# A change to a kernel

A Trainium2 kernel in raw Bass. Each change is traced through the code before it is run; then its result is given, and at the end why.

## The inputs

The reference program's inputs, by name, type and shape:

~~~text
x: float32 [8, 56, 128]
ctx_1024: float32 [8, 1500, 128]
L0_xattn_sa_ln_g: float32 [128]
L0_xattn_sa_ln_b: float32 [128]
L0_xattn_sa_in_w: float32 [384, 128]
L0_xattn_sa_in_b: float32 [384]
L0_xattn_sa_out_w: float32 [128, 128]
L0_xattn_sa_out_b: float32 [128]
L0_xattn_ca_q_ln_g: float32 [128]
L0_xattn_ca_q_ln_b: float32 [128]
L0_xattn_ca_kv_ln_g: float32 [128]
L0_xattn_ca_kv_ln_b: float32 [128]
L0_xattn_ca_in_w: float32 [384, 128]
L0_xattn_ca_in_b: float32 [384]
L0_xattn_ca_out_w: float32 [128, 128]
L0_xattn_ca_out_b: float32 [128]
L0_xattn_moe_ln_g: float32 [128]
L0_xattn_moe_ln_b: float32 [128]
L0_xattn_router_w: float32 [8, 128]
L0_xattn_router_b: float32 [8]
L0_xattn_e_fc1_w: float32 [8, 512, 128]
L0_xattn_e_fc1_b: float32 [8, 512]
L0_xattn_e_fc2_w: float32 [8, 128, 512]
L0_xattn_e_fc2_b: float32 [8, 128]
L1_xattn_Wq: float32 [128, 128]
L1_xattn_bq: float32 [128]
L1_xattn_Wk: float32 [128, 128]
L1_xattn_bk: float32 [128]
L1_xattn_Wv: float32 [128, 128]
L1_xattn_bv: float32 [128]
L1_xattn_Wo: float32 [128, 128]
L1_xattn_bo: float32 [128]
L1_xattn_ln_gamma: float32 [128]
L1_xattn_ln_beta: float32 [128]
~~~

## The kernel

This version passes the check below. Parts that the changes do not touch are left out, as marked.

~~~python
from contextlib import ExitStack
import numpy as np
import concourse.bass as bass
from concourse import mybir
ALU = mybir.AluOpType
ACT = mybir.ActivationFunctionType
AX = mybir.AxisListType
F32 = mybir.dt.float32
BF16 = mybir.dt.bfloat16
B, L, D, T = 8, 56, 128, 1500
H, DH = 16, 8
E, DFF = 8, 512
EPS = 1e-5
N = B * L
TT, TP = 4, 112
PAIRS = H // 2
PR = 2 * DH
K_PART = (0, 0, 0, 1, 1, 2)
Q_PART = (0, 1, 2, 0, 1, 0)
TERMS = len(K_PART)
SROWS = TERMS * PR
MROWS = 2
KROWS = SROWS + MROWS
PC = 2 * L
KC = 125
NCH = T // KC
STEPS = NCH
HSTEP = STEPS // 2
TPAD = KC * (NCH - 1) + 128
THIRD = T // 3
CPT = NCH // 3
VW = 9
VCOLS = 160
SCALE = float(DH) ** -0.5
TILES = PAIRS * 3
CPE = DFF // D
FC1_AHEAD = 2
CHUNKS = E * CPE
HT, HN = TT // 2, N // 2
PTB = 4
WB = 3
N_LN = 5
RB0, TRI0 = 3 * D, 3 * D + E
K_STEP, V_STEP, BACK_STEP, FORTH_STEP, CTX_STEP = 0, 4, 7, 11, STEPS - 3
Q2_STEP, Q1_STEP = 1, 10
START_TILES = 18
def spread_tiles(own, per):
    tiles = [(0, j) for j in range(TILES - own, TILES)] + [(1, j) for j in range(TILES)]
    assert sum(per) == len(tiles)
    return [tiles[sum(per[:k]):sum(per[:k + 1])] for k in range(STEPS)]
STEP_TILES = spread_tiles(0, (3, 3, 3, 2, 2, 2, 2, 2, 1, 1, 2, 1))
OWN_MX_STEP, NEXT_MX_STEP = 1, 6
FIRST_TILES = spread_tiles(TILES - START_TILES, (3, 3, 3, 3, 2, 2, 3, 3, 2, 2, 2, 2))
FIRST_OWN_MX_STEP, FIRST_NEXT_MX_STEP = 3, 8
OUT_AT, LN_AT, ROUTER_AT, GATES_AT, B2_AT = (5, 10), (6, 10), (6, 11), (7, 9), (7, 11)
LN5_AT, Q2_AT = (1, 9), (1, 10)
START_NORM, START_LN, START_Q, START_SPLIT = 2, 5, 8, (9, 13, 14)
SPLIT2_AT = ((1, 11), (2, 4), (2, 5))
TERNARY_AT = ((4, 5), (4, 6), (4, 7), (4, 9), (4, 10), (4, 11), (5, 4), (5, 5), (5, 6), (5, 7), (5, 9))
TAIL_BACK, TAIL_FORTH, TAIL_OUT, TAIL_LN, TAIL_ROUTER, TAIL_GATES, TAIL_B2 = 1, 3, 5, 9, 11, 18, 20
TAIL_EXP, V0_PLACE = 15, 10
V0_LN, V0_Q, V0_MAX = 4, 6, 21
V0_TILES = {i: ((2 * (i - 13), 2 * (i - 13) + 1) if i < 19 else (i - 7,)) for i in range(13, CHUNKS - 1)}
SA_STEPS = B + 4
SA_PIECES = {1: (("t", 0, 0), ("t", 0, 1)), 2: (("t", 0, 2),), 3: (("k", 0, 0),), 4: (("k", 0, 1),),
             5: (("k", 0, 2),), 6: (("out", 0, 0),), 7: (("t", 1, 0), ("ln", 0, 0)), 8: (("-", 0, 0), ("q", 0, 0)),
             9: (("-", 0, 0), ("t", 1, 1)), 10: (("t", 1, 2),)}
class Unit:
    def __init__(self, s, it, c):
        self.s, self.it, self.c = s, it, c
        self.par = c % 2
        self.u = c if it is None else it * 2 + c
    def __add__(self, d):
        return Unit(self.s, self.it, self.c + d)
    def exists(self):
        return 0 <= self.c < B
    def later(self, d):
        g = B * self.s + self.c + d
        return Unit(g // B, None, g % B) if g < 2 * B else None
    def first(self):
        return self.s == 0 and self.c == 0
    def tiles(self, k):
        if not (self + 1).exists():
            return []
        return FIRST_TILES[k] if self.first() else STEP_TILES[k]
    def mx_steps(self):
        return (FIRST_OWN_MX_STEP, FIRST_NEXT_MX_STEP) if self.first() else (OWN_MX_STEP, NEXT_MX_STEP)
    def count(self, per, off):
        base = (B * self.s + self.c) * per + off
        return base if self.it is None else self.it * (2 * per) + base
    def pass_par_count(self, per, off):
        base = self.c // 2 * per + off
        return base if self.it is None else self.it * per + base
    def par_count(self, per, off):
        base = (B // 2 * self.s + self.c // 2) * per + off
        return base if self.it is None else self.it * per + base
def wait(eng, sem, value):
    if not isinstance(value, int) or value > 0:
        eng.wait_ge(sem, value)
def run_windows(s, window):
    for u in range(B):
        window(Unit(s, None, u))
PARTS = (range(0, 1), range(1, TT), range(0, HT), range(HT, TT), range(0, HT), range(HT, TT))
def token_tiles(n):
    return PARTS[n - 1] if n else range(TT)
def token_slice(ts):
    return slice(ts[0], ts[-1] + 1)
def token_cols(ts):
    return slice(TP * ts[0], TP * (ts[-1] + 1))
def build_kernel(nc, x_in, ctx_in, ctxT_in, watt_in, vec_in, rows_in, rwT_in, w1T_in, w2T_in, b2_in,
                 ident_in, mask_in, out):
    with ExitStack() as ctx:
        def sb(name, shape, dt=F32):
            return ctx.enter_context(nc.sbuf_tensor(name, shape, dt))
        def sem(name):
            return ctx.enter_context(nc.semaphore(name))
        ST = ctx.enter_context(nc.psum_tensor("ST", [128, 2, 2, 512], F32))
        SM = ctx.enter_context(nc.psum_tensor("SM", [128, 2, 512], F32))
        PO = ctx.enter_context(nc.psum_tensor("PO", [128, 512], F32))
        MI = ctx.enter_context(nc.psum_tensor("MI", [128, 512], F32))
        MX = [ST[0:MROWS * 4, k % 2, 0, 4 * PC:4 * PC + L].bitcast(BF16) for k in (NEXT_MX_STEP, OWN_MX_STEP)]
        MX_APART = MI[0:MROWS * 4, 0:L].bitcast(BF16)
        OT = ST[:, FORTH_STEP % 2, 1, 4 * PC:4 * PC + L]
        ident = sb("ident", [128, 128])
        identb = sb("identb", [128, 128], BF16)
        vec = sb("vec", [128, 3 * WB + 2 * N_LN + E * CPE])
        rows = sb("rows", [TP, 3 * D + E + E * E])
        watt = sb("watt", [128, 3, 4, 128])
        rwT = sb("rwT", [128, E])
        b2 = sb("b2", [E, 128])
        xt = sb("xt", [TP, TT, D])
        xn = sb("xn", [TP, TT, D])
        hT = sb("hT", [128, N])
        xstat = sb("xstat", [TP, TT, 6])
        xmv = sb("xmv", [TP, TT, 2])
        xvar = sb("xvar", [TP, TT])
        xrstd = sb("xrstd", [TP, TT])
        half_neg = sb("half_neg", [128, 16])
        euler = sb("euler", [TP, TT, E])
        ones_rows = sb("ones_rows", [MROWS, TPAD], BF16)
        ones_row = sb("ones_row", [1, TP])
        qf = sb("qf", [128, N])
        qr = sb("qr", [128, N])
        qsplit = sb("qsplit", [128, 3, N], BF16)
        qall = sb("qall", [SROWS, PAIRS, N], BF16)
        qst = [sb(f"qst{i}", [KROWS, PAIRS, PC], BF16) for i in range(2)]
        kf = sb("kf", [128, T])
        kr = sb("kr", [128, T])
        ksplit = [sb(f"ksplit{i}", [128, 3, T], BF16) for i in range(2)]
        kst = [sb(f"kst{i}", [KROWS, PAIRS, TPAD], BF16) for i in range(2)]
        cxs = sb("cxs", [128, 2 * NCH * D])
        cx = [cxs[0:KC, NCH * D * i:NCH * D * (i + 1)].rearrange("p (c d) -> p c d", d=D) for i in range(2)]
        cstat = sb("cstat", [KC, NCH, 6])
        cmv = [sb(f"cmv{i}", [KC, NCH, 2]) for i in range(2)]
        cvar = [sb(f"cvar{i}", [KC, NCH]) for i in range(2)]
        crstd = [sb(f"crstd{i}", [KC, NCH]) for i in range(2)]
        xT = [sb(f"xT{i}", [128, T]) for i in range(2)]
        vaug = [sb(f"vaug{i}", [KC, NCH, VCOLS]) for i in range(2)]
        pts = sb("pts", [128, PTB * 2 * 4 * PC])
        PT = pts[:].rearrange("p (b c n) -> p b c n", b=PTB, c=2)
        po = sb("po", [128, 2 * PC])
        on = sb("on", [L, 2, H, DH])
        rden = sb("rden", [L, H])
        attnT = sb("attnT", [128, N])
        mxp = sb("mxp", [PC, PAIRS, 3])
        nmx = sb("nmx", [PC, 4])
        mparts = sb("mparts", [PC, MROWS, 4], BF16)
        mrow = sb("mrow", [MROWS * 4, 2, PC], BF16)
        mask = sb("mask", [128, H + 2])
        member = sb("member", [SROWS, 2])
        q_sa, k_sa = qf, qr
        qbd = sb("qbd", [128, 2, H, L])
        p_sa = sb("p_sa", [PC, 2, PAIRS, L])
# ... lines 174 to 194 left out
        K_BANKS = (ST[:, 0, 0], ST[:, 0, 1], MI)
        def tile_bank(j, banks):
            if j % banks < banks - 2:
                return ST[0:PC, 1, j % banks, 0:THIRD]
            return SM[0:PC, j % 2, 0:THIRD]
        def bias_q(layer):
            return vec[:, WB * layer:WB * layer + 1]
        def bias_k(layer):
            return vec[:, WB * layer + 1:WB * layer + 2]
        def bias_v(layer):
            return vec[:, WB * layer + 2:WB * layer + 3]
        def ln_vec(n, which):
            at = 3 * WB + 2 * n + which
            return vec[:, at:at + 1]
        LN_SA, LN_CAQ, LN_CAKV, LN_MOE, LN_L1 = range(N_LN)
        X_LN = (LN_SA, LN_CAQ, LN_CAQ, LN_MOE, LN_MOE, LN_L1, LN_L1)
        Q_TILES = (PARTS[0], PARTS[1], PARTS[4], PARTS[5])
        Q_LN = (1, 2, 5, 6)
# ... lines 213 to 225 left out
        qall_loaded = sem("qall_loaded")
        op_full, x_added = sem("op_full"), sem("x_added")
        sa_qp_full, sa_q, sa_kp_full, sa_k, sa_qbd, sa_vp_full, sa_v_evac, sa_sm_full, sa_max, sa_sub = (
            sem("sa_qp_full"), sem("sa_q"), sem("sa_kp_full"), sem("sa_k"), sem("sa_qbd"), sem("sa_vp_full"),
            sem("sa_v_evac"), sem("sa_sm_full"), sem("sa_max"), sem("sa_sub"))
        sa_exp, sa_tp_full, sa_pt, sa_pv, sa_po, sa_pot, sa_rden, sa_norm, sa_ont, sa_att = (
            sem("sa_exp"), sem("sa_tp_full"), sem("sa_pt"), sem("sa_pv"), sem("sa_po"), sem("sa_pot"),
            sem("sa_rden"), sem("sa_norm"), sem("sa_ont"), sem("sa_att"))
        wabs_ready, gam_full, gam_ready, thr_ready, tern1, tern2, tern3, wq_ready = (
            sem("wabs_ready"), sem("gam_full"), sem("gam_ready"), sem("thr_ready"), sem("tern1"), sem("tern2"),
            sem("tern3"), sem("wq_ready"))
        cstat_ready, cmv_ready, cvar_ready, crstd_ready, cn_ready = (
            sem("cstat_ready"), sem("cmv_ready"), sem("cvar_ready"), sem("crstd_ready"), sem("cn_ready"))
        xt_full, xt_evac, kp_full, k_evac, kr_done, k2_done, k3_done, vp_full, v_evac = (
            sem("xt_full"), sem("xt_evac"), sem("kp_full"), sem("k_evac"), sem("kr_done"), sem("k2_done"),
            sem("k3_done"), sem("vp_full"), sem("v_evac"))
        kst_loaded = [[sem(f"kst_loaded{h}{p}") for p in range(2)] for h in range(2)]
        qst_ready, sm_full, sm_red, nmx_ready, m1_ready, mparts_ready, mx_full, mx_evac = (
            sem("qst_ready"), sem("sm_full"), sem("sm_red"), sem("nmx_ready"), sem("m1_ready"),
            sem("mparts_ready"), sem("mx_full"), sem("mx_evac"))
        q_placed = [[sem(f"q_placed{h}{p}") for p in range(2)] for h in range(2)]
        shift_loaded = [[sem(f"shift_loaded{h}{p}") for p in range(2)] for h in range(2)]
        st_full, exp_done, pv_done, po_evac, pot_full, rden_ready, norm_done, ont_full, ont_evac = (
            sem("st_full"), sem("exp_done"), sem("pv_done"), sem("po_evac"), sem("pot_full"),
            sem("rden_ready"), sem("norm_done"), sem("ont_full"), sem("ont_evac"))
        rt_full, lg_ready, cmp_ready, rank_ready, gexp_in, gexp_done, gate_step, gates_ready = (
            sem("rt_full"), sem("lg_ready"), sem("cmp_ready"), sem("rank_ready"),
            sem("gexp_in"), sem("gexp_done"), sem("gate_step"), sem("gates_ready"))
        gt_full, gT_ready, b2_full, b2_added = sem("gt_full"), sem("gT_ready"), sem("b2_full"), sem("b2_added")
        fc1_full, gelu_done, fc2_step, expert_added = (
            sem("fc1_full"), sem("gelu_done"), sem("fc2_step"), sem("expert_added"))
        stored = sem("stored")
        block = ctx.enter_context(nc.Block())
        @block.sync
        def _(sp):
            sp.dma_start(xt[:], x_in.rearrange("(t p) d -> p t d", p=TP)).then_inc(ld_x, 16)
            sp.dma_start(ident[:], ident_in).then_inc(ld_x, 16)
            sp.dma_start(vec[:], vec_in).then_inc(ld_vec, 16)
            sp.dma_start(watt[:], watt_in.rearrange("l w i o -> i l w o")).then_inc(ld_w, 16)
            def load_ctx(n):
                if n.it is not None or n.c >= 2:
                    sp.wait_ge(xt_full, (n + -2).count(3, 3))
                src = ctx_in[bass.ds(n.u, 1)].rearrange("a (p c) d -> (a p) c d", c=NCH)
                sp.dma_start(cx[n.par][:], src).then_inc(ld_ctx[n.par], 16)
            def load_xT(n):
                sp.wait_ge(vp_full, (n + -2).count(3, 3))
                src = ctxT_in[bass.ds(n.u, 1)].rearrange("a d t -> (a d) t")
                sp.dma_start(xT[n.par][:], src).then_inc(ld_xT[n.par], 16)
            sp.dma_start(mask[:], mask_in).then_inc(ld_mask, 16)
            load_ctx(Unit(0, None, 0))
            load_ctx(Unit(0, None, 1))
            sp.dma_start(rows[:], rows_in.partition_broadcast(TP)).then_inc(ld_rows, 16)
            sp.dma_start(rwT[:], rwT_in).then_inc(ld_rows, 16)
            sp.dma_start(b2[:], b2_in).then_inc(ld_rows, 16)
            for hh in range(2):
                sp.dma_start(member[hh * DH * TERMS:(hh + 1) * DH * TERMS],
                             mask_in[hh * DH, H:H + 2].partition_broadcast(DH * TERMS)).then_inc(ld_member, 16)
            def load_expert(e):
                w1 = w1T_in[bass.ds(e, 1)].rearrange("a i f -> (a i) f")
                w2 = w2T_in[bass.ds(e, 1)].rearrange("a f c d -> (a f) c d")
                sp.dma_start(w1s[e], w1).then_inc(ld_exp[e], 16)
                sp.dma_start(w2s[e], w2).then_inc(ld_exp[e], 16)
            def load_qall(n):
                cols = token_cols(Q_TILES[n])
                for part, ready in enumerate((q1_ready, q2_ready, q3_ready)):
                    sp.wait_ge(ready, n + 1)
                    for t in range(TERMS):
                        if Q_PART[t] == part:
                            sp.dma_start(qall[t:SROWS:TERMS, :, cols], qsplit[:, part, cols]
                                         ).then_inc(qall_loaded, 16)
            sp.wait_ge(padded, 1)
            for stack in kst:
                width = stack.shape[2]
                sp.dma_start(stack[SROWS:KROWS], ones_rows[:, 0:width].unsqueeze(1).broadcast_to(
                    [MROWS, PAIRS, width])).then_inc(ld_ones, 16)
            def restack(n, half):
                split = n.count(3, 3)
                if n.s or n.it is not None or n.c >= 2:
                    sp.wait_ge(st_full, (n + -2).count(STEPS, HSTEP * (half + 1)))
                sp.wait_ge(k3_done, split)
                for t in range(TERMS):
                    sp.dma_start(kst[n.par][t:SROWS:TERMS, 4 * half:4 * half + 4, 0:T],
                                 ksplit[n.par][64 * half:64 * half + 64, K_PART[t], :]
                                 ).then_inc(kst_loaded[half][n.par], 16)
            def place(n, half):
                if n.s == 0 and n.c in (1, 2):
                    sp.wait_ge(qall_loaded, 16 * TERMS * n.c)
                if n.s == 1 and n.c in (1, B // 2):
                    sp.wait_ge(qall_loaded, 16 * TERMS * (3 + n.c // (B // 2)))
                if n.s or n.c >= 2:
                    sp.wait_ge(st_full, (n + -2).count(STEPS, HSTEP * (half + 1)))
                pairs = slice(4 * half, 4 * half + 4)
                for hh in range(2):
                    rows_of = slice(hh * DH * TERMS, (hh + 1) * DH * TERMS)
                    sp.dma_start(qst[n.par][rows_of, pairs, L * hh:L * (hh + 1)],
                                 qall[rows_of, pairs, L * n.c:L * (n.c + 1)]).then_inc(q_placed[half][n.par], 16)
            def window(n):
                nxt, k_unit, xT_unit = n.later(1), n.later(2), n.later(3)
                if (n + 1).exists() and not (n.s == 1 and n.c == 0):
                    place(n + 1, 1)
                    restack(n + 1, 1)
                if n.s == 0 and n.c == B - 1:
                    restack(nxt, 1)
                if n.s == 1 and n.c == 2:
                    load_qall(3)
                if n.s == 0 and (n + 4).exists():
                    load_ctx(n + 4)
                if (n + 2).exists():
                    place(n + 2, 0)
                if k_unit is not None:
                    restack(k_unit, 0)
                if xT_unit is not None and xT_unit.s == 1:
                    load_xT(xT_unit)
                if n.s == 0 and n.c in (3, 4):
                    load_expert(n.c - 3)
                if n.s == 0 and n.c >= 5:
                    sp.wait_ge(xt_full, Unit(0, None, B - 1).count(3, 3))
                    load_expert(n.c - 3)
            u0, u1 = Unit(0, None, 0), Unit(0, None, 1)
            load_ctx(Unit(0, None, 2))
            load_ctx(Unit(0, None, 3))
            restack(u0, 0)
            restack(u0, 1)
            load_qall(0)
            place(u1, 0)
            restack(u1, 0)
            load_qall(1)
            run_windows(0, window)
            v0 = Unit(1, None, 0)
            restack(v0 + 1, 1)
            sp.wait_ge(pv_done, Unit(0, None, B - 1).count(STEPS, STEPS))
            for e in range(5, E):
                load_expert(e)
            load_qall(2)
            place(v0 + 1, 0)
            place(v0 + 1, 1)
            run_windows(1, window)
            rows_out = out.rearrange("(t p) d -> p t d", p=TP)
            for h in range(2):
                sp.wait_ge(x_added, 5 + h)
                sp.dma_start(rows_out[:, HT * h:HT * (h + 1)], xt[:, HT * h:HT * (h + 1)]).then_inc(stored, 16)
            sp.wait_ge(stored, 32)
        @block.gpsimd
        def _(pool):
            nc.gpsimd.memset(half_neg[:], -0.5)
            nc.gpsimd.memset(euler[:], float(np.e))
            nc.gpsimd.memset(mean_w[:], 1.0 / (D * D))
            nc.gpsimd.memset(ones_rows[:], 1.0)
            nc.gpsimd.memset(ones_row[:], 1.0)
            for s in range(2):
                nc.gpsimd.memset(qst[s][0:SROWS], 0.0)
                last = nc.gpsimd.memset(kst[s][0:SROWS, :, T:TPAD], 0.0)
            last.then_inc(padded, 1)
            def spread_q(b):
                pool.wait_ge(sa_q, 1)
                wait(pool, sa_sm_full, b - 1)
                nc.gpsimd.tensor_tensor(
                    qbd[:, b % 2], q_sa[:, L * b:L * (b + 1)].unsqueeze(1).broadcast_to([128, H, L]),
                    mask[:, 0:H].unsqueeze(2).broadcast_to([128, H, L]), ALU.mult).then_inc(sa_qbd, 1)
            def token_rstd(n):
                pool.wait_ge(xvar_ready, n + 1)
                t = token_slice(token_tiles(n))
                nc.gpsimd.tensor_tensor(xrstd[:, t], xvar[:, t], half_neg[0:TP, t], ALU.pow).then_inc(xrstd_ready, 1)
            def ctx_rstd(n):
                pool.wait_ge(cvar_ready, n.count(1, 1))
                nc.gpsimd.tensor_tensor(crstd[n.par][:], cvar[n.par][:], half_neg[0:KC, 0:NCH], ALU.pow).then_inc(crstd_ready, 1)
            def ctx_normalise(n, thirds=range(3)):
                pool.wait_ge(crstd_ready, n.count(1, 1))
                for i in thirds:
                    for c in range(CPT * i, CPT * (i + 1)):
                        last = nc.gpsimd.tensor_scalar(cx[n.par][:, c], cx[n.par][:, c], cmv[n.par][:, c, 0:1],
                                                       crstd[n.par][:, c:c + 1], ALU.subtract, ALU.mult)
                    last.then_inc(cn_ready, 1)
            def k_rest(n, i):
                wait(pool, k3_done, n.count(3, i - 2))
                pool.wait_ge(k_evac, n.count(6, 2 * i + 2))
                c = slice(THIRD * i, THIRD * (i + 1))
                nc.gpsimd.tensor_tensor(kr[:, c], kf[:, c], ksplit[n.par][:, 0, c], ALU.subtract).then_inc(kr_done, 1)
            def k_third_part(n, i):
                pool.wait_ge(k2_done, n.count(3, i + 1))
                c = slice(THIRD * i, THIRD * (i + 1))
                nc.gpsimd.tensor_tensor(ksplit[n.par][:, 2, c], kr[:, c], ksplit[n.par][:, 1, c],
                                        ALU.subtract).then_inc(k3_done, 1)
            def gates_exp(h):
                pool.wait_ge(gexp_in, h + 1)
                t = slice(HT * h, HT * (h + 1))
                nc.gpsimd.tensor_tensor(gates[:, t], euler[:, t], lg[:, t], ALU.pow).then_inc(gexp_done, 1)
            def k_parts(n, ln_unit, between=None):
                k_rest(n, 0)
                k_rest(n, 1)
                if between is not None:
                    between()
                k_third_part(n, 0)
                k_rest(n, 2)
                k_third_part(n, 1)
                k_third_part(n, 2)
                if ln_unit is not None:
                    ctx_rstd(ln_unit)
            def window(n):
                k_unit = n.later(2)
                if n.s == 0 and n.c == B - 1:
                    k_parts(k_unit, None, lambda: gates_exp(0))
                elif k_unit is not None:
                    k_parts(k_unit, None)
                if n.first():
                    ctx_rstd(n + 3)
                if n.s == 0 and (n + 3).exists():
                    ctx_normalise(n + 3)
                if n.s == 0 and (n + 4).exists():
                    ctx_rstd(n + 4)
                if n.s == 0 and n.c == 5:
                    token_rstd(3)
                if n.s == 1 and n.c == 0:
                    token_rstd(6)
            pool.wait_ge(padded, 1)
            token_rstd(0)
            u0, u1 = Unit(0, None, 0), Unit(0, None, 1)
            pool.wait_ge(ld_mask, 16)
            spread_q(0)
            spread_q(1)
            for i in range(SA_STEPS):
                if i + 2 < B:
                    spread_q(i + 2)
                if i == 0:
                    ctx_rstd(u0)
                if i == 3:
                    ctx_rstd(u1)
                if i == 7:
                    token_rstd(1)
                if i == 8:
                    ctx_rstd(u0 + 2)
                if i in (4, 5, 6):
                    ctx_normalise(u1, (i - 4,))
                if i in (9, 10):
                    ctx_normalise(u0 + 2, (i - 9,))
                for kind, unit, third in SA_PIECES.get(i - 1, ()):
                    if kind == "k":
                        k_rest(u0, third)
                for kind, unit, third in SA_PIECES.get(i - 3, ()):
                    if kind == "k":
                        k_third_part(u0, third)
            token_rstd(2)
            k_parts(u1, None, lambda: ctx_normalise(u0 + 2, (2,)))
            run_windows(0, window)
            token_rstd(4)
# ... lines 471 to 474 left out
        def _(act):
            def evac_sa_v():
                for i in range(2):
                    act.wait_ge(sa_vp_full, i + 1)
                    if i == 0:
                        act.wait_ge(v_ones, 1)
                    dst = vaug_sa[:, 4 * i:4 * i + 4, 0:H * VW].rearrange("k b (h c) -> k b h c", c=VW)[:, :, :, 0:DH]
                    nc.scalar.activation(dst, ST[0:L, 0, i].rearrange("k (b h c) -> k b h c", b=4, c=DH),
                                         ACT.Copy).then_inc(sa_v_evac, 1)
            def evac_xT(n, thirds=range(3)):
                for i in thirds:
                    act.wait_ge(xt_full, n.count(3, i + 1))
                    if i == 0 and (n.it is not None or n.c >= 2):
                        act.wait_ge(vp_full, (n + -2).count(3, 3))
                    nc.scalar.activation(xT[n.par][:, THIRD * i:THIRD * (i + 1)], MI[:, 0:THIRD], ACT.Identity,
                                         bias=ln_vec(LN_CAKV, 1), scale=ln_vec(LN_CAKV, 0)).then_inc(xt_evac, 1)
# ... lines 491 to 511 left out
            def evac_mx(n, half):
                act.wait_ge(mx_full, n.count(2, half + 1))
                prev = n + -1
                if n.s or n.it is not None or n.c >= 1:
                    act.wait_ge(shift_loaded[half][prev.par], prev.par_count(16, 16))
                bank = MX_APART if n.s == 1 and n.c == 0 and half == 0 else MX[half]
                nc.scalar.activation(mrow[:, half, :], bank, ACT.Copy
                                     ).then_inc(mx_evac, 1)
            def shift(n, half):
                act.wait_ge(mx_evac, n.count(2, half + 1))
                act.dma_start(qst[n.par][SROWS:KROWS, 4 * half:4 * half + 4, 0:PC], mrow[:, half, :]
                              ).then_inc(shift_loaded[half][n.par], 16)
            def exp_step(n, k):
                act.wait_ge(st_full, n.count(STEPS, k + 1))
                wait(act, pv_done, n.count(STEPS, k + 1 - PTB))
                nc.scalar.activation(PT[:, k % PTB], ST[:, k % 2, :, 0:4 * PC], ACT.Exp, scale=SCALE
                                     ).then_inc(exp_done, 1)
            def evac_po(n):
                act.wait_ge(pv_done, n.count(STEPS, STEPS))
                nc.scalar.activation(po[:], PO[:, 0:2 * PC], ACT.Copy).then_inc(po_evac, 1)
            def evac_on(n, bank=OT):
                act.wait_ge(ld_vec, 16)
                act.wait_ge(ont_full, n.count(1, 1))
                nc.scalar.activation(attnT[:, bass.ds(n.u * L, L)], bank, ACT.Identity,
                                     bias=bias_v(n.s + 1)).then_inc(ont_evac, 1)
# ... lines 537 to 558 left out
            def start_pass():
                first = Unit(0, None, 0)
                for i in range(3):
                    evac_v(first, i)
                evac_xT(first + 2, (0, 1))
                evac_mx(first, 0)
                shift(first, 0)
                evac_xT(first + 2, (2,))
# ... lines 567 to 571 left out
            evac_sa_v()
            u0, u1 = Unit(0, None, 0), Unit(0, None, 1)
            def evac_piece(kind, unit, third):
                n = Unit(0, None, unit)
                if kind == "t":
                    evac_xT(n, (third,))
                if kind == "k":
                    evac_k(n, third)
# ... lines 580 to 606 left out
            run_windows(0, window)
            last, v0 = Unit(0, None, B - 1), Unit(1, None, 0)
            def gelu(h, i):
                g = CHUNKS * h + i
                act.wait_ge(fc1_full, g + 1)
                wait(act, fc2_step, g + 1 - CPE)
                nc.scalar.activation(h1[:, i % CPE], ST[:, 0, i % 2, 0:HN], ACT.Gelu,
                                     bias=vec[:, B1_AT + i:B1_AT + i + 1]).then_inc(gelu_done, 1)
# ... lines 615 to 627 left out
            run_windows(1, window)
            evac_po(Unit(1, None, B - 1))
            evac_on(Unit(1, None, B - 1))
        @block.vector
        def _(dve):
            def token_stats(n):
                if n == 0:
                    dve.wait_ge(ld_x, 32)
                elif n >= 5:
                    dve.wait_ge(expert_added, E * (n - 4))
                else:
                    dve.wait_ge(x_added, n)
                ts = token_tiles(n)
                for t in ts:
                    last = nc.vector.bn_stats(xstat[:, t], xt[:, t])
                last.then_inc(xstat_ready, 1)
                dve.wait_ge(xstat_ready, n + 1)
                for t in ts:
                    last = nc.vector.bn_aggr(xmv[:, t], xstat[:, t])
                last.then_inc(xmv_ready, 1)
                dve.wait_ge(xmv_ready, n + 1)
                nc.vector.tensor_scalar(xvar[:, ts[0]:ts[-1] + 1], xmv[:, ts[0]:ts[-1] + 1, 1], EPS, None, ALU.add
                                        ).then_inc(xvar_ready, 1)
            def token_normalise(n):
                dve.wait_ge(xrstd_ready, n + 1)
                for t in token_tiles(n):
                    last = nc.vector.tensor_scalar(xn[:, t], xt[:, t], xmv[:, t, 0:1], xrstd[:, t:t + 1],
                                                   ALU.subtract, ALU.mult)
                last.then_inc(xn_ready, 1)
            def token_gain(n):
                dve.wait_ge(lnt_full, n + 1)
                if n == 0:
                    dve.wait_ge(ld_vec, 16)
                cols = token_cols(token_tiles(n))
                src = (SM[:, 0] if n == 0 else MI)[:, 0:cols.stop - cols.start]
                nc.vector.tensor_scalar(hT[:, cols], src, ln_vec(X_LN[n], 0), ln_vec(X_LN[n], 1),
                                        ALU.mult, ALU.add).then_inc(hT_ready, 1)
            def split_q(n, parts=range(3)):
# ... lines 666 to 679 left out
                if 2 in parts:
                    dve.wait_ge(q2_ready, n + 1)
                    nc.vector.tensor_tensor(qsplit[:, 2, c], qr[:, c], qsplit[:, 1, c], ALU.subtract
                                            ).then_inc(q3_ready, 1)
            def ctx_stats(n, chunks):
                if chunks[0] == 0:
                    dve.wait_ge(ld_ctx[n.par], n.par_count(16, 16))
                for c in chunks:
                    last = nc.vector.bn_stats(cstat[:, c], cx[n.par][:, c])
                if chunks[-1] == NCH - 1:
                    last.then_inc(cstat_ready, 1)
            def ctx_aggregate(n):
                for c in range(NCH):
                    last = nc.vector.bn_aggr(cmv[n.par][:, c], cstat[:, c])
                last.then_inc(cmv_ready, 1)
                dve.wait_ge(cmv_ready, n.count(1, 1))
                nc.vector.tensor_scalar(cvar[n.par][:], cmv[n.par][:, :, 1], EPS, None, ALU.add).then_inc(cvar_ready, 1)
            def ctx_normalise(n, thirds=range(3)):
                dve.wait_ge(crstd_ready, n.count(1, 1))
                for i in thirds:
                    for c in range(CPT * i, CPT * (i + 1)):
                        last = nc.vector.tensor_scalar(cx[n.par][:, c], cx[n.par][:, c], cmv[n.par][:, c, 0:1],
                                                       crstd[n.par][:, c:c + 1], ALU.subtract, ALU.mult)
                    last.then_inc(cn_ready, 1)
            def k_second_part(n, i):
                dve.wait_ge(kr_done, n.count(3, i + 1))
                c = slice(THIRD * i, THIRD * (i + 1))
                nc.vector.tensor_copy(ksplit[n.par][:, 1, c], kr[:, c]).then_inc(k2_done, 1)
            def reduce_tile(n, j, banks=2):
                dve.wait_ge(sm_full, n.count(TILES, j + 1))
                nc.vector.tensor_reduce(mxp[:, j // 3, j % 3:j % 3 + 1], tile_bank(j, banks), AX.X,
                                        ALU.max).then_inc(sm_red, 1)
            def max_parts(n, half):
                dve.wait_ge(sm_red, n.count(TILES, TILES // 2 * (half + 1)))
                nc.vector.tensor_reduce(nmx[:], mxp[:, 4 * half:4 * half + 4], AX.X, ALU.max, negate=True
                                        ).then_inc(nmx_ready, 1)
                wait(dve, mx_full, n.count(2, half))
                dve.wait_ge(nmx_ready, n.count(2, half + 1))
                nc.vector.tensor_copy(mparts[:, 0], nmx[:]).then_inc(m1_ready, 1)
                dve.wait_ge(m1_ready, n.count(2, half + 1))
                nc.vector.tensor_tensor(mparts[:, 1], nmx[:], mparts[:, 0], ALU.subtract).then_inc(mparts_ready, 1)
            def place_q(n, half):
                if half == 0:
                    dve.wait_ge(qall_loaded, 16 * TERMS * (2 * n.s + 1))
                    dve.wait_ge(ld_member, 32)
                if n.s:
                    dve.wait_ge(st_full, (n + -2).count(STEPS, HSTEP * (half + 1)))
                pairs = slice(4 * half, 4 * half + 4)
                for hh in range(2):
                    last = nc.vector.tensor_scalar(
                        qst[n.par][0:SROWS, pairs, L * hh:L * (hh + 1)], qall[:, pairs, bass.ds(n.u * L, L)],
                        member[:, hh:hh + 1], None, ALU.mult)
                last.then_inc(qst_ready, 1)
            def normalise(back, full, rden_sem, done, full_at, rden_at, par):
                dve.wait_ge(full, full_at)
                heads = back[0:L, 0:H * VW].rearrange("q (h x) -> q h x", x=VW)
                nc.vector.reciprocal(rden[:], heads[:, :, DH]).then_inc(rden_sem, 1)
                dve.wait_ge(rden_sem, rden_at)
                nc.vector.tensor_tensor(on[:, par], heads[:, :, 0:DH],
                                        rden[:].unsqueeze(2).broadcast_to([L, H, DH]), ALU.mult).then_inc(done, 1)
            def normalise_unit(n):
                normalise(MI, pot_full, rden_ready, norm_done, n.count(1, 1), n.count(1, 1), n.par)
            def add_projection(n):
                dve.wait_ge(op_full, n + 1)
                t = token_slice(PARTS[n])
                width = D * (t.stop - t.start)
                bank = PO if n % 2 else MI
                nc.vector.tensor_tensor(xt[:, t], xt[:, t], bank[0:TP, 0:width].rearrange("p (t d) -> p t d", d=D),
                                        ALU.add).then_inc(x_added, 1)
# ... lines 749 to 787 left out
            def copy_gates(h):
                dve.wait_ge(gt_full, h + 1)
                nc.vector.tensor_copy(gT[:, HN * h:HN * (h + 1)], MI[0:E, 0:HN]).then_inc(gT_ready, 1)
            def add_b2(h):
                t = slice(HT * h, HT * (h + 1))
                dve.wait_ge(b2_full, h + 1)
                nc.vector.tensor_tensor(xt[:, t], xt[:, t], MI[0:TP, 0:HT * D].rearrange("p (t d) -> p t d", d=D),
                                        ALU.add).then_inc(b2_added, 1)
# ... lines 796 to 827 left out
                    dve.wait_ge(tern3, 4)
                    nc.vector.tensor_tensor(watt[:, 2], watt[:, 2], wt[:, 1], ALU.add).then_inc(wq_ready, 1)
            def window(n):
                nxt, k_unit = n + 1, n.later(2)
                ln_unit = n + 4 if n.s == 0 and (n + 4).exists() else None
                if not nxt.exists():
                    max_parts(n, 1)
                for k in range(STEPS):
                    tiles = n.tiles(k)
                    if tiles:
                        reduce_tile(n + tiles[0][0], tiles[0][1])
                        if k == 0 and not n.first():
                            max_parts(n, 1)
                    if k == BACK_STEP + 1 and (n + -1).exists():
                        normalise_unit(n + -1)
                    if nxt.exists():
                        for ahead, j in tiles[1:]:
                            reduce_tile(n + ahead, j)
                            if not ahead and j == TILES - 1:
                                max_parts(n, 1)
                        if (1, TILES // 2 - 1) in tiles:
                            max_parts(nxt, 0)
                    if 0 <= k - K_STEP - 1 < 3 and k_unit is not None:
                        k_second_part(k_unit, k - K_STEP - 1)
                    if n.s == 0 and (n.c, k) in TERNARY_AT:
                        ternary_weights(TERNARY_AT.index((n.c, k)))
                    if n.s == 0 and (n.c, k) == OUT_AT:
                        add_projection(2)
                    if n.s == 0 and (n.c, k) == (5, 11):
                        token_stats(3)
                    if n.s == 0 and (n.c, k) == (6, 9):
                        token_normalise(3)
                    if n.s == 0 and (n.c, k) == LN_AT:
                        token_gain(3)
                    if n.s == 0 and (n.c, k) == (7, 0):
                        router_ranks(0)
                    if n.s == 0 and (n.c, k) == (7, 5):
                        router_gates(0)
                    if n.s == 0 and (n.c, k) == GATES_AT:
                        copy_gates(0)
                    if n.s == 1 and (n.c, k) == (0, 9):
                        token_stats(6)
                    if n.s == 1 and (n.c, k) == (0, 11):
                        token_normalise(6)
                    if n.s == 1 and (n.c, k) == LN5_AT:
                        token_gain(6)
                    if n.s == 1 and (n.c, k) in SPLIT2_AT:
                        split_q(3, (SPLIT2_AT.index((n.c, k)),))
                    if n.s == 1 and (n.c, k) == OUT_AT:
                        add_projection(4)
                    if n.first() and k == 3:
                        ctx_stats(n + 3, range(6, NCH))
                    if n.first() and k == 4:
                        dve.wait_ge(cstat_ready, (n + 3).count(1, 1))
                        ctx_aggregate(n + 3)
                    if ln_unit is not None:
                        if k in (5, 6, 7, 8):
                            ctx_stats(ln_unit, range(3 * (k - 5), 3 * (k - 4)))
                        if k == 10:
                            dve.wait_ge(cstat_ready, ln_unit.count(1, 1))
                            ctx_aggregate(ln_unit)
            every = range(NCH)
            u0, u1 = Unit(0, None, 0), Unit(0, None, 1)
            nc.vector.memset(vaug_sa[:], 1.0).then_inc(v_ones, 1)
            token_stats(0)
            token_normalise(0)
            token_gain(0)
            for buf in vaug:
                last = nc.vector.memset(buf[:], 1.0)
            last.then_inc(v_ones, 1)
            dve.wait_ge(ld_mask, 16)
            dve.wait_ge(sa_qp_full, 1)
            nc.vector.tensor_scalar(q_sa[:], MI[:, 0:N], bias_q(0), None, ALU.add).then_inc(sa_q, 1)
            ctx_stats(u0, every)
            dve.wait_ge(cstat_ready, u0.count(1, 1))
            ctx_aggregate(u0)
            nc.vector.tensor_reduce(wabs[:], watt[:, 2], AX.X, ALU.add, apply_absolute_value=True
                                    ).then_inc(wabs_ready, 1)
            for i in range(SA_STEPS):
                if i < B:
                    dve.wait_ge(sa_sm_full, i + 1)
                    wait(dve, sa_sub, i)
                    scores = SM[0:PC, 0, 0:N].rearrange("q (p k) -> q p k", p=PAIRS)
                    nc.vector.tensor_reduce(nmx_sa[:], scores, AX.X, ALU.max, negate=True).then_inc(sa_max, 1)
                    dve.wait_ge(sa_max, i + 1)
                    wait(dve, sa_tp_full, i - 1)
                    nc.vector.tensor_tensor(p_sa[:, i % 2], scores,
                                            nmx_sa[:].unsqueeze(2).broadcast_to([PC, PAIRS, L]), ALU.add
                                            ).then_inc(sa_sub, 1)
                if i == 6:
                    add_projection(0)
                    token_stats(1)
                if i == 7:
                    token_normalise(1)
                if i == 8:
                    token_gain(1)
                if i == 9:
                    split_q(0)
                if 0 <= i - 3 < B:
                    normalise(SM[:, 1], sa_pot, sa_rden, sa_norm, i - 2, i - 2, (i - 3) % 2)
                for kind, unit, third in SA_PIECES.get(i - 2, ()):
                    if kind == "k":
                        k_second_part(u0, third)
                if i == 0:
                    dve.wait_ge(gam_full, 1)
                    nc.vector.tensor_copy(gam[:], MI[:, 0:4]).then_inc(gam_ready, 1)
                    ctx_normalise(u0, (0, 1))
                if i == 1:
                    ctx_normalise(u0, (2,))
                    ctx_stats(u1, every)
                if i == 2:
                    dve.wait_ge(cstat_ready, u1.count(1, 1))
                    ctx_aggregate(u1)
                if i == 6:
                    ctx_stats(u0 + 2, every)
                if i == 7:
                    dve.wait_ge(cstat_ready, (u0 + 2).count(1, 1))
                    ctx_aggregate(u0 + 2)
            add_projection(1)
            token_stats(2)
            ctx_stats(u0 + 3, range(6))
            first = u0
            place_q(first, 0)
            place_q(first, 1)
            for j in range(START_TILES):
                reduce_tile(first, j, banks=4)
                if j == START_NORM:
                    token_normalise(2)
                if j == START_LN:
                    token_gain(2)
                if j in START_SPLIT:
                    split_q(1, (START_SPLIT.index(j),))
                if j in (0, 4, 7):
                    k_second_part(first + 1, (0, 4, 7).index(j))
                if j == TILES // 2 - 1:
                    max_parts(first, 0)
            run_windows(0, window)
            add_b2(0)
            v0 = Unit(1, None, 0)
            for i in range(CHUNKS):
                if i == TAIL_BACK:
                    normalise_unit(Unit(0, None, B - 1))
                if i == TAIL_OUT:
                    add_projection(3)
                    token_stats(4)
                    token_normalise(4)
                if i == TAIL_LN:
                    token_gain(4)
                if i == TAIL_ROUTER:
                    router_ranks(1)
                if i == TAIL_EXP:
                    router_gates(1)
                if i == TAIL_GATES:
                    copy_gates(1)
                if i == TAIL_B2:
                    add_b2(1)
                if i % CPE == CPE - 1:
                    add_expert(0, i // CPE)
            token_stats(5)
            token_normalise(5)
            for i in range(CHUNKS):
                if i == V0_LN:
                    token_gain(5)
                if i == V0_Q:
                    split_q(2)
                if i == V0_PLACE:
                    place_q(v0, 0)
                    place_q(v0, 1)
                for j in V0_TILES.get(i, ()):
                    reduce_tile(v0, j)
                    if j == TILES // 2 - 1:
                        max_parts(v0, 0)
                if i % CPE == CPE - 1:
                    add_expert(1, i // CPE)
            run_windows(1, window)
            normalise_unit(Unit(1, None, B - 1))
            add_projection(5)
        @block.tensor
        def _(pe):
            mm = nc.tensor.matmul
            def misc_free(prev):
                if prev is not None:
                    pe.wait_ge(*prev)
            def transpose_tokens(n, prev=None):
                misc_free(prev)
                pe.wait_ge(xn_ready, n + 1)
                for i, t in enumerate(token_tiles(n)):
                    bank = SM[:, 0] if n == 0 else MI
                    last = nc.tensor.transpose(bank[:, TP * i:TP * (i + 1)], xn[:, t], ident[0:TP, 0:TP])
                last.then_inc(lnt_full, 1)
                return hT_ready, n + 1
            def project_q(n, prev):
                misc_free(prev)
                pe.wait_ge(hT_ready, Q_LN[n] + 1)
                c = token_cols(Q_TILES[n])
                mm(MI[:, 0:c.stop - c.start], watt[:, n // 2 + 1, 0], hT[:, c], start=True, stop=True
                   ).then_inc(qp_full, 1)
                return qf_ready, n + 1
            def project_out(n, done, prev=None):
                misc_free(prev)
                pe.wait_ge(*done)
                layer = n // 2
                bank = PO if n % 2 else MI
                for i, t in enumerate(PARTS[n]):
                    tile = bank[0:TP, D * i:D * (i + 1)]
                    mm(tile, attnT[:, TP * t:TP * (t + 1)], watt[:, layer, 3], start=True, stop=False)
                    last = mm(tile, ones_row[:], rows[0:1, D * layer:D * (layer + 1)], start=False, stop=True)
                last.then_inc(op_full, 1)
                return x_added, n + 1
            def router(h, prev):
                misc_free(prev)
                pe.wait_ge(hT_ready, 4 + h)
                for t in range(HT):
                    at = HN * h + TP * t
                    last = mm(MI[0:TP, E * t:E * (t + 1)], hT[:, at:at + TP], rwT[:], start=True, stop=True)
                last.then_inc(rt_full, 1)
                return lg_ready, h + 1
            def transpose_gates(h, prev):
                misc_free(prev)
                pe.wait_ge(gates_ready, h + 1)
                for t in range(HT):
                    last = nc.tensor.transpose(MI[0:E, TP * t:TP * (t + 1)], gates[:, HT * h + t], ident[0:TP, 0:TP])
                last.then_inc(gt_full, 1)
                return gT_ready, h + 1
            def project_b2(h, prev):
                misc_free(prev)
                for t in range(HT):
                    at = HN * h + TP * t
                    last = mm(MI[0:TP, D * t:D * (t + 1)], gT[:, at:at + TP], b2[:], start=True, stop=True)
                last.then_inc(b2_full, 1)
                return b2_added, h + 1
            def transpose_ctx(n, i, prev):
                misc_free(prev)
                pe.wait_ge(cn_ready, n.count(3, i + 1))
                for c in range(CPT):
                    last = nc.tensor.transpose(MI[:, KC * c:KC * (c + 1)], cx[n.par][:, CPT * i + c],
                                               ident[0:KC, 0:KC])
                last.then_inc(xt_full, 1)
                return xt_evac, n.count(3, i + 1)
            def project_k(n, i, prev, bank=MI):
                misc_free(prev)
                if n.s == 0:
                    pe.wait_ge(xt_evac, n.count(3, i + 1))
                else:
                    pe.wait_ge(ld_xT[n.par], n.pass_par_count(16, 16))
                mm(bank[:, 0:THIRD], watt[:, n.s + 1, 1], xT[n.par][:, THIRD * i:THIRD * (i + 1)],
                   start=True, stop=True).then_inc(kp_full, 1)
                return k_evac, n.count(6, 2 * i + 2)
            def project_v(n, i, prev):
                misc_free(prev)
                if i == 0 and n.s == 0:
                    pe.wait_ge(xt_evac, n.count(3, 3))
                for c in range(CPT):
                    at = KC * (CPT * i + c)
                    last = mm(MI[0:KC, D * c:D * (c + 1)], xT[n.par][:, at:at + KC], watt[:, n.s + 1, 2],
                              start=True, stop=True)
                last.then_inc(vp_full, 1)
                return v_evac, n.count(3, i + 1)
            def project_k_apart(n, prev):
                for i in range(3):
                    last = project_k(n, i, prev, K_BANKS[i])
                return last
            def transpose_max(n, half):
                if n.first() and half == 0:
                    pe.wait_ge(identb_ready, 1)
                pe.wait_ge(mparts_ready, n.count(2, half + 1))
                bank = MX_APART if n.s == 1 and n.c == 0 and half == 0 else MX[half]
                nc.tensor.transpose(bank, mparts[:].rearrange("q m p -> q (m p)"),
                                    identb[0:PC, 0:PC]).then_inc(mx_full, 1)
            def transpose_po(back):
                rows_of = ident[:].rearrange("k (p x) -> k p x", x=32)
                for half in range(2):
                    for hh in range(2):
                        at = 4 * VW * (2 * half + hh)
                        last = mm(back[0:L, at:at + 4 * VW], po[:, PC * half + L * hh:PC * half + L * (hh + 1)],
                                  rows_of[:, :, VW * hh:VW * (hh + 1)], start=True, stop=True,
                                  skip_group_check=True)
                return last
            def output_back(n, prev):
                misc_free(prev)
                pe.wait_ge(po_evac, n.count(1, 1))
                transpose_po(MI).then_inc(pot_full, 1)
                return norm_done, n.count(1, 1)
            def output_forth(n, bank=OT):
                pe.wait_ge(norm_done, n.count(1, 1))
                mm(bank, on[:, n.par].rearrange("q h d -> q (h d)"), ident[0:L, 0:L], start=True, stop=True
                   ).then_inc(ont_full, 1)
# ... lines 1115 to 1132 left out
            def q_here(n, half):
                if n.c == 0:
                    pe.wait_ge(qst_ready, 2 * n.s + half + 1)
                else:
                    pe.wait_ge(q_placed[half][n.par], 32 * (n.s * (3 + n.par) + n.c // 2 + n.par))
            def max_tile(n, j, banks=2):
                if j == 0:
                    q_here(n, 0)
                    pe.wait_ge(kst_loaded[0][n.par], n.par_count(16 * TERMS, 16 * TERMS))
                if j == TILES // 2:
                    q_here(n, 1)
                    pe.wait_ge(kst_loaded[1][n.par], n.par_count(16 * TERMS, 16 * TERMS))
                wait(pe, sm_red, n.count(TILES, j + 1 - banks))
                at = THIRD * (j % 3)
                mm(tile_bank(j, banks), qst[n.par][0:SROWS, j // 3], kst[n.par][0:SROWS, j // 3, at:at + THIRD],
                   start=True, stop=True).then_inc(sm_full, 1)
# ... lines 1149 to 1206 left out
            def run_pass(s, prev):
                for c in range(B):
                    prev = window(Unit(s, None, c), prev)
                return prev
            u0, u1 = Unit(0, None, 0), Unit(0, None, 1)
            pe.wait_ge(ld_x, 32)
            transpose_tokens(0)
# ... lines 1214 to 1228 left out
            def piece(kind, unit, third, prev):
                n = Unit(0, None, unit)
                if kind == "t":
                    return transpose_ctx(n, third, prev)
# ... lines 1233 to 1298 left out
            pe.wait_ge(ld_ones, 32)
            prev = project_v(u0, 0, prev)
            for j in range(START_TILES):
                max_tile(u0, j, banks=4)
                if j in (0, 2):
                    prev = project_v(u0, j // 2 + 1, prev)
                if j == START_LN - 1:
                    prev = transpose_tokens(2, prev)
                if j == START_Q - 1:
                    prev = project_q(1, prev)
                if j in (10, 13, 16):
                    prev = transpose_ctx(u0 + 2, (10, 13, 16).index(j), prev)
                if j == TILES // 2 + 3:
                    transpose_max(u0, 0)
            prev = run_pass(0, prev)
            last, v0 = Unit(0, None, B - 1), Unit(1, None, 0)
            def fc1(h, i):
                g = CHUNKS * h + i
# ... lines 1317 to 1374 left out
            prev = run_pass(1, prev)
            last = Unit(1, None, B - 1)
            values(last, STEPS - 2)
            values(last, STEPS - 1)
# ... lines 1379 to 1381 left out
def _orders():
    n = np.arange(D)
    q_order = (n % PAIRS) * PR + n // PAIRS
    k_order = ((n // 64) * 4 + n % 4) * PR + n % 64 // 4
    half, member, pair, dim = n // 64, n // 32 % 2, n // 8 % 4, n % 8
    o_order = (8 * half + 2 * pair + member) * DH + dim
    return q_order, k_order, o_order
def kernel(**inputs):
# ... lines 1390 to 1394 left out
    def attention(wq, wk, wv, wo, k_order):
        return np.stack([wq.T[:, q_order], wk.T[:, k_order], wv.T, wo.T[o_order]])
# ... lines 1397 to 1408 left out
    before = np.tril(np.ones((E, E), np.float32), -1)
# ... lines 1410 to 1427 left out
    for name, array in arrays.items():
        feeds[f"in_{name}"] = np.ascontiguousarray(array)
        args.append(nc.dram_tensor(f"in_{name}", array.shape, F32, kind="ExternalInput").ap())
    args.append(nc.dram_tensor("out_x", (N, D), F32, kind="ExternalOutput").ap())
# ... lines 1432 to 1435 left out
~~~

## The check

Each version is built for the chip and then run in the instruction-level simulator with its race detector on. The run must end, and the outputs must be finite and agree with the reference within bounds. A version can fail by a data race, a semaphore race, a deadlock, NaN or inf, wrong values, a read of memory that it has not written, or a refusal by the build. The simulator fills memory that was never written with NaN and refuses most reads of bytes that still belong to an earlier tile.

## Change 1, to the kernel above

~~~diff
--- before.py
+++ after.py
@@ -43,14 +43,14 @@
 RB0, TRI0 = 3 * D, 3 * D + E
 K_STEP, V_STEP, BACK_STEP, FORTH_STEP, CTX_STEP = 0, 4, 7, 11, STEPS - 3
 Q2_STEP, Q1_STEP = 1, 10
-START_TILES = 18
+START_TILES = 20
 def spread_tiles(own, per):
     tiles = [(0, j) for j in range(TILES - own, TILES)] + [(1, j) for j in range(TILES)]
     assert sum(per) == len(tiles)
     return [tiles[sum(per[:k]):sum(per[:k + 1])] for k in range(STEPS)]
 STEP_TILES = spread_tiles(0, (3, 3, 3, 2, 2, 2, 2, 2, 1, 1, 2, 1))
 OWN_MX_STEP, NEXT_MX_STEP = 1, 6
-FIRST_TILES = spread_tiles(TILES - START_TILES, (3, 3, 3, 3, 2, 2, 3, 3, 2, 2, 2, 2))
+FIRST_TILES = spread_tiles(TILES - START_TILES, (3, 3, 3, 3, 2, 2, 2, 2, 2, 2, 2, 2))
 FIRST_OWN_MX_STEP, FIRST_NEXT_MX_STEP = 3, 8
 OUT_AT, LN_AT, ROUTER_AT, GATES_AT, B2_AT = (5, 10), (6, 10), (6, 11), (7, 9), (7, 11)
 LN5_AT, Q2_AT = (1, 9), (1, 10)
@@ -343,10 +343,10 @@
                     load_expert(n.c - 3)
             u0, u1 = Unit(0, None, 0), Unit(0, None, 1)
             load_ctx(Unit(0, None, 2))
-            load_ctx(Unit(0, None, 3))
             restack(u0, 0)
             restack(u0, 1)
             load_qall(0)
+            load_ctx(Unit(0, None, 3))
             place(u1, 0)
             restack(u1, 0)
             load_qall(1)
@@ -945,7 +945,6 @@
                     ctx_aggregate(u0 + 2)
             add_projection(1)
             token_stats(2)
-            ctx_stats(u0 + 3, range(6))
             first = u0
             place_q(first, 0)
             place_q(first, 1)
@@ -961,6 +960,8 @@
                     k_second_part(first + 1, (0, 4, 7).index(j))
                 if j == TILES // 2 - 1:
                     max_parts(first, 0)
+                if j == TILES // 2:
+                    ctx_stats(u0 + 3, range(6))
             run_windows(0, window)
             add_b2(0)
             v0 = Unit(1, None, 0)
~~~

### Trace

1. Hunks, in order.
 - `START_TILES` 18→20: changes the split between start tiles (`banks=4`: ST[.,1,0], ST[.,1,1], SM 0 and 1) and window tiles (`banks=2`: SM only), with `sm_full`, `sm_red`.
 - `FIRST_TILES` per-step counts: entries 6 and 7 drop from 3 to 2.
 - sync: `load_ctx(Unit(0, None, 3))` moves behind `restack(u0, ..)` and `load_qall(0)`; touches cx[1], `ld_ctx[1]`, `xt_full`.
 - vector: `ctx_stats(u0 + 3, range(6))` leaves its place after `token_stats(2)`.
 - vector: the same call comes back after tile 12 of the start loop; touches cstat chunks 0..5, cx[1].

2. Does the list still add up? TILES = 8*3 = 24, own = 24-20 = 4, so 28 tiles. The counts give 4*3 + 8*2 = 28, so `assert sum(per) == len(tiles)` holds. By hand:
 - k=0: (0,20),(0,21),(0,22)
 - k=1: (0,23),(1,0),(1,1)
 - k=2: (1,2),(1,3),(1,4)
 - k=3: (1,5),(1,6),(1,7)
 - k=4: (1,8),(1,9)
 - k=5: (1,10),(1,11)
 - k=11: (1,22),(1,23)

 Formerly own = 6, with k=0: 18,19,20 and k=1: 21,22,23 of unit 0.

3. Do the score banks meet at the hand-over? Tile 18 has 18%4=2, so SM[0]; it waits `sm_red` >= 18+1-4 = 15, so tile 14, the last in SM[0], is reduced. Tile 19 takes SM[1] and waits 16, covering tile 15. Tile 20, in the window with `banks=2`, takes SM[0] and waits 19, which covers tile 18. Tile 21 waits 20 and covers tile 19. The reader calls `reduce_tile` with the same banks on each side. The last ST tiles are 16 and 17; the wait for 19 covers both reductions. The order of that wait against the step-1 scores is in PE's `window`, which is left out.

4. Do the max parts still follow the last own tile? The vector window has three places for `max_parts(n, 1)`:
 - `if not nxt.exists():` is false for unit 0.
 - `if k == 0 and not n.first():` is false for unit 0 of pass 0.
 - `for ahead, j in tiles[1:]:` with `if not ahead and j == TILES - 1: max_parts(n, 1)`.

 Only the third serves the first unit. Formerly k=1 was (0,21),(0,22),(0,23), so 23 was in `tiles[1:]`. Now (0,23) is `tiles[0]` of k=1. It goes through `reduce_tile(n + tiles[0][0], tiles[0][1])`, and `tiles[1:]` holds only (1,0),(1,1). The start loop calls only `max_parts(first, 0)`, at j=11. Hence `max_parts(first, 1)` is issued nowhere.

5. Consequence in semaphore values. After `max_parts(first, 0)`: `nmx_ready` = 1, `m1_ready` = 1, `mparts_ready` = 1. PE's `transpose_max(u0, 0)` at j=15 waits 1 and brings `mx_full` to 1. Any transpose for (u0, 1) waits `mparts_ready` >= `n.count(2, 2)` = 2.
 Vector goes on to k=5, where `(1, TILES // 2 - 1) in tiles` is true for (1,11), and calls `max_parts(nxt, 0)`. That raises `nmx_ready` to 2, then `wait(dve, mx_full, n.count(2, half))` asks for 1*2+0 = 2. The following wait asks for `nmx_ready` >= 3, which cannot be met either, since only two increments have been issued.

6. Could hidden code rescue it? `mx_full` is incremented in `transpose_max` alone, and every call after the first needs `mparts_ready` >= 2 or more. `mparts_ready` is incremented only at the end of `max_parts`, whose second call is now the stuck one. PE's `window` is left out, but no placement of its `transpose_max` calls gives `mx_full` = 2. The vector window is printed whole. Even if vector stops sooner on some other PE wait, it cannot get past this call. The engines hang in the first window.

7. Remaining places: the moved load. `load_ctx(3)` waits `xt_full` >= (u1).count(3,3) = 6, given by piece ("t",1,2) of step 10. Ahead of it, `restack(u0, ..)` needs `k3_done` 3 and `load_qall(0)` needs the parts of `split_q(0)` (vector, i=9). None of these needs cx of unit 3. Vector's wait, `ld_ctx[1]` >= 16+16 = 32, now follows `place_q`, which needs `qall_loaded` 96, issued before the load. No cycle there.

8. The moved statistics: cstat chunks 0..5 were last read by `ctx_aggregate(u0 + 2)`, whose `cmv_ready` wait vector passed at i=7. Chunks 6..11 still come in the window at k=3, and the aggregation at k=4 waits `cstat_ready`. The two parts stay in order, with `reduce_tile` calls between. The move is clean.

9. Weighing: the bank hand-over, the DMA move and the statistics move close as far as the printed lines go. The missing `max_parts(first, 1)` does not; it leaves vector waiting on `mx_full` >= 2 and `nmx_ready` >= 3 on every schedule, before any output is stored. Forecast: a deadlock in the first window.

Verdict before the run: it deadlocks (chance of passing: 2 in 100).

### Result

The version deadlocked.

~~~text
DeadlockException: Deadlock detected!
simulate(): machine quiescent with 57 timeline(s) still parked — deadlock:
  core 0 I-1060: parked on SemWait { wait: SyncWait { sync_type: semaphore, id: 190, ant_name: Some("mx_full"), wait_mode: sem_ge_imm, wait_value: Some(2), wait_reg: None }, receive_overhead_ns: 8 }
  core 0 I-127: parked on SemWait { wait: SyncWait { sync_type: semaphore, id: 200, ant_name: Some("st_full"), wait_mode: sem_ge_imm, wait_value: Some(6), wait_reg: None }, receive_overhead_ns: 0 }
  core 0 I-2720: parked on SemWait { wait: SyncWait { sync_type: semaphore, id: 185, ant_name: Some("sm_full"), wait_mode: sem_ge_imm, wait_value: Some(30), wait_reg: None }, receive_overhead_ns: 7 }
[cut]
~~~

## Trying a fix

Step 4 found it: (0, 23) heads k=1, so no `max_parts(n, 1)`. The wait for `sm_full` 30 is tile (1, 5), before step 5's k=5; `mx_full` 2 is thus likely `evac_mx(u0, 1)`, and `st_full` 6 sync's for unit 2. The message is cut.

~~~diff
--- before.py
+++ after.py
@@ -837,5 +837,5 @@
                     if tiles:
                         reduce_tile(n + tiles[0][0], tiles[0][1])
-                        if k == 0 and not n.first():
+                        if (k == 0 and not n.first()) or tiles[0] == (0, TILES - 1):
                             max_parts(n, 1)
                     if k == BACK_STEP + 1 and (n + -1).exists():
~~~

At k=1 `max_parts(u0, 1)` now follows `reduce_tile` of tile 23. It needs `sm_red` 24 and `mx_full` 1, both already due, and brings `mparts_ready` to 2 for the transpose at step 3. Only the first unit has tiles marked 0, so the call is made once. The counts, banks and moved load stay as the change set them. The remaining risk is the left-out PE window, which receives unit 1's tiles earlier; that seems small. Chance of passing: 88 in 100.

The patched version passed the check.

The pass confirms that the missing call for unit 0 was the fault and, as one whole, that the moves and the new start count hold; no hunk was run alone, and the patched version was not run on a chip. The patch cures the fault and gives up no part of the change. The forecast's "the transpose at step 3" and the reading of `mx_full` rest on left-out lines. The counts in `FIRST_TILES` are another place to mend.

## Why change 1 failed

Before the change, step 1 of the first unit was (0,21), (0,22), (0,23), so the last own tile lay in `tiles[1:]`, where `j == TILES - 1` is tested. Nothing else protected the call. With tile 23 at the head of step 1, `mparts_ready` stays at 1, so `transpose_max(u0, 1)` can never pass its wait for 2. That PE stops there, before it issues tile (1, 5), fits the message but rests on the left-out window.

The rule comes from the code: a wait whose increment is never issued cannot pass. The Trainium skill's page "Debugging Trainium Hangs" lists unsatisfiable semaphore waits as a cause of hangs, so a chip would hang too (not run).

The trace in hindsight. The forecast of a deadlock in the first window was right, and step 4 decided it. Where the vector engine stops was misplaced. Step 5's "Vector goes on to k=5" is false: it stops at k=3, on tile (1,5). Step 6's "whose second call is now the stuck one" is false: that call is never reached. Step 9's "leaves vector waiting on `mx_full` >= 2 and `nmx_ready` >= 3 on every schedule" is false for the same reason; the wait is `sm_full` >= 30. Step 6 allowed for an earlier stop. Steps 3 and 6 named PE's left-out window. The patched version keeps the moved load and statistics, so what steps 7 and 8 found, that both moves are clean, is borne out for that run.

To carry over. When a change regroups tiles into steps, list the new groups and check that any tile that triggers a call still falls in the part of the group, here `tiles[1:]`, where the trigger is tested.
